# Earlier start of the feed-forward phase: shorter shared attention sweep, reordered tail steps on each engine, new PSUM places for the first feed-forward jobs

A Trainium2 kernel in raw Bass, reviewed for correctness before it was run.

## The reference

~~~python
import numpy as np
import jax
import jax.numpy as jnp
def _softmax(x, axis=-1):
    return jax.nn.softmax(x, axis=axis)
def _gelu(x):
    return jax.nn.gelu(x, approximate=True)
def _silu(x):
    return jax.nn.silu(x)
def _sigmoid(x):
    return jax.nn.sigmoid(x)
def _layernorm(x, axis=-1, eps=1e-05):
    m = jnp.mean(x, axis=axis, keepdims=True)
    v = jnp.var(x, axis=axis, keepdims=True)
    return (x - m) / jnp.sqrt(v + eps)
def _scatter_add(tgt, idx, src, axis=0):
    return tgt.at[idx].add(src)
def _segment_sum(src, seg, n):
    return jax.ops.segment_sum(src, seg, n)
kernel_name = 'mk_flamingo_gated_d1_seqx_r8_086304'
def setup_inputs(seed: int=0):
    np.random.seed(seed)
    _w = jnp.asarray
    def _rec_inputs():
        import jax
        import jax.numpy as jnp
        _rk = jax.random.key(seed)
        x = -0.0002928 + 1 * jax.random.normal(jax.random.fold_in(_rk, 1), (32, 64, 128), jnp.float32)
        _lenS = 64 - jax.random.randint(jax.random.fold_in(_rk, 7), (32,), 0, max(1, 64 // 4) + 1, jnp.int32)
        _lenS2 = 64 - jax.random.randint(jax.random.fold_in(_rk, 8), (32,), 0, max(1, 64 // 4) + 1, jnp.int32)
        _ctx_1024P = jax.random.normal(jax.random.fold_in(_rk, 11), (32, 16, 128), jnp.float32)
        _ctx_1024c = jax.random.dirichlet(jax.random.fold_in(_rk, 511), 0.3 * jnp.ones((16,), jnp.float32), (32, 64))
        _ctx_1024t = jnp.einsum('bsk,bkd->bsd', _ctx_1024c, _ctx_1024P)
        _ctx_1024t = _ctx_1024t * jax.lax.rsqrt(jnp.mean(jnp.square(_ctx_1024t)) + 1e-12) * 0.953939
        ctx_1024 = -1.39393e-06 + 0.999914 * (_ctx_1024t + 0.3 * jax.random.normal(jax.random.fold_in(_rk, 611), (32, 64, 128), jnp.float32))
        _g = jax.random.normal(jax.random.fold_in(_rk, 9001), (2, 1), jnp.float32)
        _g = jnp.sign(_g) * jnp.maximum(jnp.abs(_g), 1.0) + (_g == 0) * 1.0
        g_xattn = _g[0]
        g_ffn = _g[1]
        return (x, ctx_1024, g_xattn, g_ffn)
    x, ctx_1024, g_xattn, g_ffn = _rec_inputs()
    def _L0_xattn_setup():
        import jax, jax.numpy as jnp
        import numpy as np
        EMBED_DIM = 128
        NUM_HEADS = 16
        HEAD_DIM = EMBED_DIM // NUM_HEADS
        key = jax.random.key(seed)
        ks = jax.random.split(key, 11)
        B, S, D = (2, 256, EMBED_DIM)
        scale = 1.0 / np.sqrt(D)
        inp = {'query': jax.random.normal(ks[0], (B, S, D), jnp.float32), 'key': jax.random.normal(ks[1], (B, S, D), jnp.float32), 'value': jax.random.normal(ks[2], (B, S, D), jnp.float32), 'Wq': jax.random.normal(ks[3], (D, D), jnp.float32) * scale, 'bq': jnp.zeros((D,), jnp.float32), 'Wk': jax.random.normal(ks[4], (D, D), jnp.float32) * scale, 'bk': jnp.zeros((D,), jnp.float32), 'Wv': jax.random.normal(ks[5], (D, D), jnp.float32) * scale, 'bv': jnp.zeros((D,), jnp.float32), 'Wo': jax.random.normal(ks[6], (D, D), jnp.float32) * scale, 'bo': jnp.zeros((D,), jnp.float32)}
        return inp
    _L0_xattn_all = _L0_xattn_setup()
    _L0_xattn_in = {k: v for k, v in _L0_xattn_all.items() if k in ('Wq', 'bq', 'Wk', 'bk', 'Wv', 'bv', 'Wo', 'bo')}
    del _L0_xattn_all
    def _L0_ffn_setup():
        import jax, jax.numpy as jnp
        import numpy as np
        EPS = 1e-05
        HEADS = 8
        DIM_KEY = 128
        K = 16
        NUM_KEYS = 32
        key = jax.random.key(seed)
        ks = jax.random.split(key, 5)
        B, T, D = (1, 128, 128)
        x = jax.random.normal(ks[0], (B, T, D), dtype=jnp.float32)
        norm_w = jnp.ones((D,), dtype=jnp.float32)
        wq = jax.random.normal(ks[1], (D, DIM_KEY * HEADS * 2), dtype=jnp.float32) * 0.02
        keys = jax.random.normal(ks[2], (HEADS, NUM_KEYS, 2, DIM_KEY), dtype=jnp.float32) * 0.02
        expert_down = jax.random.normal(ks[3], (NUM_KEYS * NUM_KEYS, D), dtype=jnp.float32) * 0.02
        expert_up = jax.random.normal(ks[4], (NUM_KEYS * NUM_KEYS, D), dtype=jnp.float32) * 0.02
        return {'x': x, 'norm_w': norm_w, 'wq': wq, 'keys': keys, 'expert_down': expert_down, 'expert_up': expert_up}
    _L0_ffn_all = _L0_ffn_setup()
    _L0_ffn_in = {k: v for k, v in _L0_ffn_all.items() if k in ('norm_w', 'wq', 'keys', 'expert_down', 'expert_up')}
    del _L0_ffn_all
    return {'x': x, 'ctx_1024': ctx_1024, 'g_xattn': g_xattn, 'g_ffn': g_ffn, 'L0_xattn_Wq': _L0_xattn_in['Wq'], 'L0_xattn_bq': _L0_xattn_in['bq'], 'L0_xattn_Wk': _L0_xattn_in['Wk'], 'L0_xattn_bk': _L0_xattn_in['bk'], 'L0_xattn_Wv': _L0_xattn_in['Wv'], 'L0_xattn_bv': _L0_xattn_in['bv'], 'L0_xattn_Wo': _L0_xattn_in['Wo'], 'L0_xattn_bo': _L0_xattn_in['bo'], 'L0_ffn_norm_w': _L0_ffn_in['norm_w'], 'L0_ffn_wq': _L0_ffn_in['wq'], 'L0_ffn_keys': _L0_ffn_in['keys'], 'L0_ffn_expert_down': _L0_ffn_in['expert_down'], 'L0_ffn_expert_up': _L0_ffn_in['expert_up']}
def reference(x, ctx_1024, g_xattn, g_ffn, L0_xattn_Wq, L0_xattn_bq, L0_xattn_Wk, L0_xattn_bk, L0_xattn_Wv, L0_xattn_bv, L0_xattn_Wo, L0_xattn_bo, L0_ffn_norm_w, L0_ffn_wq, L0_ffn_keys, L0_ffn_expert_down, L0_ffn_expert_up):
    import jax
    import jax.numpy as jnp
    def _L0_xattn_ref(query, key, value, Wq, bq, Wk, bk, Wv, bv, Wo, bo):
        import jax, jax.numpy as jnp
        import numpy as np
        EMBED_DIM = 128
        NUM_HEADS = 16
        HEAD_DIM = EMBED_DIM // NUM_HEADS
        B, S, D = query.shape
        H, Hd = (NUM_HEADS, HEAD_DIM)
        def split_heads(x):
            return x.reshape(B, S, H, Hd).transpose(0, 2, 1, 3)
        Q = split_heads(query @ Wq.T + bq)
        K = split_heads(key @ Wk.T + bk)
        V = split_heads(value @ Wv.T + bv)
        scores = jnp.einsum('bhqd,bhkd->bhqk', Q, K) / np.sqrt(Hd).astype(jnp.float32)
        attn = jax.nn.softmax(scores, axis=-1)
        out = jnp.einsum('bhqk,bhkd->bhqd', attn, V)
        out = out.transpose(0, 2, 1, 3).reshape(B, S, D)
        return out @ Wo.T + bo
    def _L0_ffn_ref(x, norm_w, wq, keys, expert_down, expert_up):
        import jax, jax.numpy as jnp
        import numpy as np
        EPS = 1e-05
        HEADS = 8
        DIM_KEY = 128
        K = 16
        NUM_KEYS = 32
        B, T, D = x.shape
        inv = jax.lax.rsqrt(jnp.mean(x * x, axis=-1, keepdims=True) + EPS)
        x_norm = x * inv * norm_w
        q = (x_norm @ wq).reshape(B, T, HEADS, 2, DIM_KEY)
        sim = jnp.einsum('bthpd,hkpd->pbthk', q, keys)
        s1, i1 = jax.lax.top_k(sim[0], K)
        s2, i2 = jax.lax.top_k(sim[1], K)
        all_idx = (i1[..., :, None] * NUM_KEYS + i2[..., None, :]).reshape(B, T, HEADS, K * K)
        all_scores = (s1[..., :, None] + s2[..., None, :]).reshape(B, T, HEADS, K * K)
        final_scores, pk = jax.lax.top_k(all_scores, K)
        final_idx = jnp.take_along_axis(all_idx, pk, axis=-1)
        wd = expert_down[final_idx]
        wu = expert_up[final_idx]
        hidden = jnp.einsum('btd,bthkd->bthk', x_norm, wd)
        hidden = jax.nn.gelu(hidden, approximate=False)
        hidden = hidden * jax.nn.relu(final_scores)
        out = jnp.einsum('bthk,bthkd->btd', hidden, wu)
        return out
    x = x + jnp.tanh(g_xattn[0]) * _L0_xattn_ref(_layernorm(x, axis=-1), ctx_1024, ctx_1024, L0_xattn_Wq, L0_xattn_bq, L0_xattn_Wk, L0_xattn_bk, L0_xattn_Wv, L0_xattn_bv, L0_xattn_Wo, L0_xattn_bo)
    x = x + jnp.tanh(g_ffn[0]) * _L0_ffn_ref(_layernorm(x, axis=-1), L0_ffn_norm_w, L0_ffn_wq, L0_ffn_keys, L0_ffn_expert_down, L0_ffn_expert_up)
    return x
_drawn_inputs = setup_inputs
def setup_inputs(seed=0):
    import zlib
    import numpy as np
    out = dict(_drawn_inputs(seed))
    spreads = {'L0_xattn_bq': (0.0, 0.439),
     'L0_xattn_bk': (0.0, 0.8),
     'L0_xattn_bv': (0.0, 0.1),
     'L0_xattn_bo': (0.0, 0.1),
     'L0_ffn_norm_w': (1.0, 0.6)}
    factors = {'L0_ffn_wq': 8.0, 'L0_ffn_keys': 8.0, 'L0_ffn_expert_down': 8.0, 'L0_ffn_expert_up': 8.0}
    for name, (base, spread) in spreads.items():
        noise = np.random.default_rng([zlib.crc32(name.encode()), seed]).standard_normal(out[name].shape)
        drawn = base * np.exp(spread * noise) if base else spread * noise
        out[name] = jnp.asarray(drawn.astype(out[name].dtype))
    for name, factor in factors.items():
        out[name] = (out[name] * factor).astype(out[name].dtype)
    return out
~~~

## The kernel before

This version passed the check below.

Parts that the change does not touch are left out, as marked.

~~~python
from contextlib import ExitStack
import concourse.bass as bass
from concourse import mybir
ALU = mybir.AluOpType
ACT = mybir.ActivationFunctionType
AX = mybir.AxisListType
F32 = mybir.dt.float32
F32R = mybir.dt.float32r
P = 128
B, S = 32, 64
D = 128
T = B * S
TILES = T // P
PAIR = P // S
H = 16
HD = D // H
G = 2
HG = H // G
HP = H // 2
VW = HD + 1
FH = 8
K = 16
NK = 32
SIDES = 2
LISTS = FH * SIDES
E = NK * NK
EC = E // P
REACH = [K // (a + 1) for a in range(K)]
CAND = sum(REACH)
ADDED = (2, 4)
MASKED = tuple(h for h in range(FH) if h not in ADDED)
SUM_ORDER = (0, 1, 2, 3, 5, 4, 6, 7)
SUMS_LATER = 3
LOWEST = -3.0e38
BELOW = 1.0 - 2.0 ** -21
EPS = 1e-5
SCALE = float(HD) ** -0.5
def flamingo_kernel(nc, x, ctx_in, g_attn, g_ffn, wq, bq, wk, bk, wv, bv, wo, bo,
# ... lines 39 to 42 left out
    with ExitStack() as stack:
        def sb(name, shape, dt=F32):
            return stack.enter_context(nc.sbuf_tensor(name, shape, dt))
        def ps(name, shape, dt=F32):
            return stack.enter_context(nc.psum_tensor(name, shape, dt))
        def sem(name):
            return stack.enter_context(nc.semaphore(name))
# ... lines 50 to 125 left out
        filled = sem("filled")
        copied = sem("copied")
        setup_filled = sem("setup_filled")
        setup_copied = sem("setup_copied")
        setup_ready = sem("setup_ready")
        ffn_stats = sem("ffn_stats")
        ffn_stats_ready = sem("ffn_stats_ready")
        ffn_rstd_step = sem("ffn_rstd_step")
        ffn_rstd = sem("ffn_rstd")
        fn_ready = sem("fn_ready")
        parts_ready = sem("parts_ready")
        ranked = sem("ranked")
        cand_ready = sem("cand_ready")
        least_step = sem("least_step")
        least_ready = sem("least_ready")
        signed = sem("signed")
        base_ready = sem("base_ready")
        masked = sem("masked")
        put_together = sem("put_together")
        head_summed = sem("head_summed")
        y_ready = sem("y_ready")
        added = sem("added")
        FIRST_SLOTS = (1, 1, 2, 1, 1)
        FIRST = len(FIRST_SLOTS)
        BODY = ("S0", "S1", "hid", "S2", "split", "S3", "S4", "x", "S5", "S6", "sim", "S7")
        ABSENT = {TILES - 2: ("sim",), TILES - 1: ("sim", "split")}
        def job(t, kind):
            at = BODY.index(kind)
            if not isinstance(t, int):
                return t * len(BODY) + (FIRST + at)
            missing = sum(len(kinds) for body, kinds in ABSENT.items() if body < t)
            missing += sum(BODY.index(kind) < at for kind in ABSENT.get(t, ()))
            return FIRST + t * len(BODY) + at - missing
        def slot(t, kind):
            return (job(t, kind) if isinstance(t, int) else FIRST + BODY.index(kind)) % 3
        def summed(t, h):
            return t * FH + (SUM_ORDER.index(h) + 1)
        LAST_JOB = job(TILES, "S0")
        def turn_job(tile):
            return (0, 2)[tile] if isinstance(tile, int) and tile < 2 else job(tile - 2, "x")
        def sims_job(tile):
            return (1, 3)[tile] if isinstance(tile, int) and tile < 2 else job(tile - 2, "sim")
        def hidden_job(tile):
            return job(tile, "hid")
        def parts_job(tile):
            return 4 if isinstance(tile, int) and tile < 1 else job(tile - 1, "split")
        w_loaded = sem("w_loaded")
        consts_loaded = sem("consts_loaded")
# ... lines 174 to 195 left out
        max_ready = sem("max_ready")
        shift_done = sem("shift_done")
        exp_done = sem("exp_done")
        probs_transposed = sem("probs_transposed")
        probs_t_ready = sem("probs_t_ready")
        mixed = sem("mixed")
        rec_ready = sem("rec_ready")
# ... lines 203 to 208 left out
        N_W = 4 + 1
        N_CONSTS = 3 + 2 + 1
        GROUPS = (slice(0, 4), slice(4, TILES))
        FFN_GROUPS = (slice(0, TILES // 2), slice(TILES // 2, TILES))
        def attention_sweep(eng, step):
            for t in range(-1, 4):
                step(t, t // 2, t % 2)
            with eng.Fori(2, TILES // 2 - 2) as j:
                for b in range(2):
                    step(j * 2 + b, j, b)
            for t in range(TILES - 4, TILES - 1):
                step(t, t // 2, t % 2)
        def attention_tail(step, t):
            step(t, t // 2, t % 2)
        def has(t):
            return not isinstance(t, int) or 0 <= t < TILES
        def reused(eng, semaphore, t, per_tile=1):
            if not (isinstance(t, int) and t < 2):
                eng.wait_ge(semaphore, (t - 1) * per_tile)
        def emptied(eng, semaphore, t, per_tile=1):
            if not (isinstance(t, int) and t < 1):
                eng.wait_ge(semaphore, t * per_tile)
        def ffn_sweep(eng, step):
            for t in range(2):
                step(t, 0, t, t > 0, True, True)
            with eng.Fori(1, TILES // 2 - 1) as j:
                for b in range(2):
                    step(j * 2 + b, j, b, True, True, True)
            for t in range(TILES - 2, TILES):
                step(t, t // 2, t % 2, True, t + 1 < TILES, t + 2 < TILES)
        def at(buf, t):
            if isinstance(t, int):
                return buf[:, t, :]
            return buf[:, bass.ds(t, 1), :].rearrange("p a d -> p (a d)")
        STEPS = ("first", "struck", "second", "candidates", "best first", "best struck", "best second")
        POOL_WIDTHS = [width for width in sorted(set(REACH)) if width == 1 or width > 4]
# ... lines 245 to 255 left out
        TURNED = [keys_sb[:, n // SIDES, n % SIDES, :] for n in range(2 * SIDES)]
        TURNED += [stage[:, n, :] for n in range(LISTS)]
        TURNED += [down_sb[:, n, :] for n in range(EC)]
        SETUP_JOBS = len(TURNED) // 4 + 1
# ... lines 260 to 262 left out
        def _(sp):
# ... lines 264 to 272 left out
            sp.dma_start(bo_rows[:, :], bo.rearrange("(a d) -> a d", a=1).broadcast_to([P, D])).then_inc(consts_loaded, 16)
            sp.dma_start(keys_sb[:, :, :, :], keys.rearrange("(g h) k s c -> (h k) g s c", g=FH * NK // P)).then_inc(ffn_loaded, 16)
            sp.dma_start(stage[:, :, :], wq_ffn.rearrange("d (n c) -> d n c", c=P)).then_inc(ffn_loaded, 16)
            sp.dma_start(norm_col[:, :], norm_w.rearrange("(d a) -> d a", a=1)).then_inc(ffn_loaded, 16)
# ... lines 277 to 294 left out
        def _(pool):
            pool.memset(minus_half[:, :], -0.5).then_inc(pool_step, 1)
            pool.wait_ge(consts_loaded, 16 * N_CONSTS)
            for b in range(2):
                for s in range(PAIR):
                    pool.tensor_copy(v_blocks[b][:, s, :, HD], value_mask[:, :]).then_inc(ones_ready, 1)
            def reciprocal_std(n):
                tiles = GROUPS[n]
                pool.wait_ge(stats_ready, n + 1)
                pool.tensor_scalar(rstd[:, tiles], mean_var[:, tiles, 1], EPS, None, ALU.add).then_inc(rstd_step, 1)
                pool.wait_ge(rstd_step, n + 1)
                pool.tensor_tensor(rstd[:, tiles], rstd[:, tiles], minus_half[:, tiles], ALU.pow).then_inc(rstd_ready, 1)
            pool.wait_ge(pool_step, 1)
            reciprocal_std(0)
            pool.wait_ge(gate_ready, 1)
            pool.tensor_tensor(bo_rows[:, :], bo_rows[:, :], gate[:, 0:1].broadcast_to([P, D]), ALU.mult
                               ).then_inc(pool_step, 1)
            def add_bias(n):
                tiles = slice(n * TILES // 2, (n + 1) * TILES // 2)
                pool.tensor_tensor(x_biased[:, tiles, :], x_all[:, tiles, :],
                                   bo_rows[:, :].rearrange("p (a d) -> p a d", a=1).broadcast_to([P, TILES // 2, D]),
                                   ALU.add).then_inc(xb_ready, 1)
            def mask_keys(t, b):
                pool.wait_ge(qk_ready, (t + 1) * 2)
                reused(pool, scored, t)
                pool.tensor_tensor(
                    k_masked[b][:, :, :, :],
                    k_t[b][:, :].rearrange("p (s a k) -> p s a k", s=PAIR, a=1).broadcast_to([P, PAIR, HG, S]),
                    head_mask[:, :].rearrange("p (a h c) -> p a h c", a=1, c=1).broadcast_to([P, PAIR, HG, S]),
                    ALU.mult).then_inc(k_masked_ready, 1)
            mask_keys(0, 0)
            reciprocal_std(1)
            pool.wait_ge(pool_step, 2)
            def step(t, half, b):
                if has(t + 2):
                    mask_keys(t + 2, b)
                if isinstance(t, int) and t in (0, 1):
                    add_bias(t)
            attention_sweep(pool, step)
            def ffn_reciprocal(n):
                tiles, done = FFN_GROUPS[n], 3 * n
                pool.wait_ge(ffn_stats_ready, n + 1)
                pool.tensor_scalar(ffn_scale[:, tiles], ffn_mean_var[:, tiles, 1], 1.0 + EPS, EPS * EPS, ALU.mult, ALU.add
                                   ).then_inc(ffn_rstd_step, 1)
                pool.wait_ge(ffn_rstd_step, done + 1)
                pool.tensor_tensor(ffn_scale[:, tiles], ffn_scale[:, tiles], minus_half[:, tiles], ALU.pow
                                   ).then_inc(ffn_rstd_step, 1)
                pool.wait_ge(ffn_rstd_step, done + 2)
                pool.tensor_tensor(ffn_shift[:, tiles], ffn_mean_var[:, tiles, 0], ffn_scale[:, tiles], ALU.mult
                                   ).then_inc(ffn_rstd_step, 1)
                pool.wait_ge(ffn_rstd_step, done + 3)
                pool.tensor_scalar(ffn_shift[:, tiles], ffn_shift[:, tiles], -1.0, None, ALU.mult).then_inc(ffn_rstd, 1)
            def split(t, b):
                pool.wait_ge(copied, sims_job(t) + 1)
                if not (isinstance(t, int) and t < 2):
                    pool.wait_ge(copied, parts_job(t - 2) + 1)
                flat = sims[b][:, :, :]
                hi = parts[b][:, :, :, 0, :].rearrange("p h s k -> p (h s) k")
                lo = parts[b][:, :, :, 1, :].rearrange("p h s k -> p (h s) k")
                pool.tensor_tensor(lo, flat, hi, ALU.subtract).then_inc(parts_ready, 1)
            def add_input(t, half, b):
                pool.wait_ge(copied, (LAST_JOB if isinstance(t, int) and t == TILES - 1 else job(t + 1, "x")) + 1)
                if not (isinstance(t, int) and t < 2):
                    pool.wait_ge(stored[b], half * 16)
                pool.tensor_tensor(result[b][:, :], ffn_y[b][:, :], at(x2_all, t), ALU.add).then_inc(added, 1)
            def candidates(t):
                pool.wait_ge(ranked, t * len(STEPS) + (STEPS.index("second") + 1))
                add_ranks(pool, POOL_WIDTHS).then_inc(cand_ready, 1)
            def put_scores(t, n):
                h = ADDED[n]
                pool.wait_ge(base_ready, t * len(ADDED) + (n + 1))
                pool.tensor_tensor(excess[h], excess[h], base[n][:, :], ALU.add).then_inc(put_together, 1)
            ffn_reciprocal(0)
            split(0, 0)
            candidates(0)
            ffn_reciprocal(1)
            def ffn_step(t, half, b, prev, next1, next2):
                if next1:
                    split(t + 1, 1 - b)
                put_scores(t, 0)
                if next1:
                    candidates(t + 1)
# ... lines 377 to 382 left out
        def _(act):
# ... lines 384 to 390 left out
            act.wait_ge(w_transposed, 1)
            act.copy(weights_t[:, 0:3, :], ps_qk[:, 0:3, :]).then_inc(w_ready, 1)
            act.wait_ge(gate_ready, 1)
            act.activation(weights_t[:, 3, :], ps_qk[:, 3, :], ACT.Copy, scale=gate[:, 0:1]).then_inc(w_ready, 1)
            def copy_xc(t, b):
                act.wait_ge(xc_transposed, t + 1)
                reused(act, projected, t)
                reused(act, values_projected, t)
                act.copy(x_t[b][:, :], x_t_ps).then_inc(xc_ready, 1)
                act.copy(ctx_t[b][:, :, :, :],
                         ctx_t_ps.rearrange("p (s a k) -> p s a k", s=PAIR, a=1)
                         .broadcast_to([P, PAIR, 2, S])).then_inc(xc_ready, 1)
            def copy_qk(t, b):
                act.wait_ge(projected, t + 1)
                reused(act, scored, t)
                reused(act, k_masked_ready, t)
                act.activation(q_t[b][:, :], ps_qk[:, 0, :], ACT.Identity, bias=bias_cols[:, 0:1]).then_inc(qk_ready, 1)
                act.activation(k_t[b][:, :], ps_qk[:, 1, :], ACT.Identity, bias=bias_cols[:, 1:2]).then_inc(qk_ready, 1)
            def exponents(t, b):
                act.wait_ge(shift_done, t + 1)
                reused(act, probs_transposed, t)
                act.activation(probs[b][:, :], shifted[b][:, :], ACT.Exp, scale=SCALE).then_inc(exp_done, 1)
# ... lines 413 to 417 left out
            def copy_probs(t, b):
                act.wait_ge(probs_transposed, t + 1)
                reused(act, mixed, t)
                act.copy(probs_t[b][:, :, :], probs_t_ps[:, :, :]).then_inc(probs_t_ready, 1)
            copy_xc(0, 0)
            copy_xc(1, 1)
# ... lines 424 to 426 left out
            for n in range(SETUP_JOBS):
                act.wait_ge(setup_filled, n + 1)
                bank = setup_banks[n % 2]
                if n < 5:
                    target = keys_t[:, :, :] if n == 0 else wq_t[:, 4 * n - 4:4 * n, :]
                    act.copy(target.rearrange("p n c -> p (n c)"), bank).then_inc(setup_copied, 1)
                else:
                    target = down_t[:, 4 * n - 20:4 * n - 16, :].rearrange("p n c -> p (n c)") if n < 7 else key_w[:, :]
                    act.activation(target, bank, ACT.Copy, scale=norm_col[:, 0:1]).then_inc(setup_copied, 1)
            def step(t, half, b):
                if has(t + 2):
                    copy_qk(t + 2, b)
# ... lines 439 to 444 left out
                if has(t):
                    copy_probs(t, b)
                if isinstance(t, int) and t == 3:
                    act.wait_ge(up_loaded, 32)
                    act.copy(select[:, :], mix_y[:, :, :].rearrange("p n c -> p (n c)")).then_inc(setup_ready, 1)
            def normalise_ffn(t, b):
                if not (isinstance(t, int) and t < 2):
                    act.wait_ge(filled, turn_job(t - 2) + 1)
                bias, scale = (v[:, t:t + 1] if isinstance(t, int) else v[:, bass.ds(t, 1)] for v in (ffn_shift, ffn_scale))
                act.activation(fn[b][:, :], at(x2_all, t), ACT.Identity, bias=bias, scale=scale).then_inc(fn_ready, 1)
            attention_sweep(act, step)
            act.wait_ge(ffn_rstd, 1)
            normalise_ffn(0, 0)
            normalise_ffn(1, 1)
            attention_tail(step, TILES - 1)
            def copy_turned(t, b, n):
                if not (isinstance(t, int) and t < 2):
                    act.wait_ge(filled, hidden_job(t - 2) + 1)
                act.copy(fn_t[b][:, :], ring[n][:, 0:P]).then_inc(copied, 1)
            def copy_sims(t, b, n):
                act.wait_ge(filled, sims_job(t) + 1)
                if not (isinstance(t, int) and t < 2):
                    act.wait_ge(least_ready, t - 1)
                    act.wait_ge(parts_ready, t - 1)
                    act.wait_ge(filled, parts_job(t - 2) + 1)
                act.copy(parts[b][:, :, :, 0, :].rearrange("p h s k -> p (h s) k").bitcast(F32R),
                         ring[n][:, 0:LISTS * NK].rearrange("p (n k) -> p n k", k=NK))
                act.copy(sims[b][:, :, :].rearrange("p n k -> p (n k)"), ring[n][:, 0:LISTS * NK]).then_inc(copied, 1)
            def gelu(t, b, n):
                act.wait_ge(filled, hidden_job(t) + 1)
                if not (isinstance(t, int) and t < 2):
                    act.wait_ge(y_ready, t - 1)
                act.activation(hidden[b][:, :], ring[n], ACT.Gelu).then_inc(copied, 1)
            def copy_parts(t, b, n):
                act.wait_ge(filled, parts_job(t) + 1)
                if not (isinstance(t, int) and t < 2):
                    act.wait_ge(filled, job(t - 2, "S7") + 1)
                act.copy(parts_t[b][:, :, :].rearrange("p n t -> p (n t)"), ring[n]).then_inc(copied, 1)
            def copy_excess(t, h, b):
                act.wait_ge(filled, job(t, f"S{h}") + 1)
                if h == ADDED[0]:
                    act.wait_ge(least_ready, t + 1)
                if not (isinstance(t, int) and t < 1):
                    act.wait_ge(head_summed, summed(t - 1, h))
                if h in ADDED:
                    act.activation(excess[h], ring[slot(t, f"S{h}")], ACT.Relu, bias=least_neg[b][:, h:h + 1]
                                   ).then_inc(copied, 1)
                else:
                    act.activation(excess[h], ring[slot(t, f"S{h}")], ACT.Relu).then_inc(copied, 1)
            def sign_excess(t, n):
                act.wait_ge(copied, job(t, f"S{ADDED[n]}") + 1)
                if not (isinstance(t, int) and t < 1):
                    act.wait_ge(put_together, (t - 1) * len(ADDED) + (n + 1))
                act.activation(base[n][:, :], excess[ADDED[n]], ACT.Sign).then_inc(signed, 1)
            def scale_base(t, n, b):
                act.wait_ge(signed, t * len(ADDED) + (n + 1))
                act.activation(base[n][:, :], base[n][:, :], ACT.Copy, scale=least[b][:, ADDED[n]:ADDED[n] + 1]
                               ).then_inc(base_ready, 1)
            for t in range(2):
                act.wait_ge(filled, turn_job(t) + 1)
                copy_turned(t, t, FIRST_SLOTS[turn_job(t)])
                copy_sims(t, t, FIRST_SLOTS[sims_job(t)])
                attention_tail(step, TILES + t)
            copy_parts(0, 0, FIRST_SLOTS[parts_job(0)])
            act.wait_ge(ffn_rstd, 2)
            def ffn_step(t, half, b, prev, next1, next2):
                if next2:
                    normalise_ffn(t + 2, b)
                copy_excess(t, 0, b)
                copy_excess(t, 1, b)
                gelu(t, b, slot(t, "hid"))
                copy_excess(t, 2, b)
                if next1:
                    copy_parts(t + 1, 1 - b, slot(t, "split"))
                sign_excess(t, 0)
                copy_excess(t, 3, b)
                scale_base(t, 0, b)
                copy_excess(t, 4, b)
                act.wait_ge(filled, job(t, "x") + 1)
                if prev:
                    if not (isinstance(t, int) and t < 3):
                        act.wait_ge(added, t - 2)
                    y = act.copy(ffn_y[1 - b][:, :], ring[slot(t, "x")][:, 512:512 + D])
                    if not next2:
                        y.then_inc(copied, 1)
                if next2:
                    copy_turned(t + 2, b, slot(t, "x"))
                sign_excess(t, 1)
                copy_excess(t, 5, b)
                scale_base(t, 1, b)
                copy_excess(t, 6, b)
                if next2:
                    copy_sims(t + 2, b, slot(t, "sim"))
                copy_excess(t, 7, b)
            ffn_sweep(act, ffn_step)
            act.wait_ge(filled, LAST_JOB + 1)
            act.wait_ge(added, TILES - 2)
            act.copy(ffn_y[(TILES - 1) % 2][:, :], ring[(LAST_JOB) % 3][:, 512:512 + D]).then_inc(copied, 1)
        @block.vector
        def _(dve):
            for b in range(2):
                dve.memset(v_blocks[b][:, :, :, 0:HD], 0.0).then_inc(ones_ready, 1)
            def statistics(n):
                tiles = range(TILES)[GROUPS[n]]
                dve.wait_ge(x_loaded[n], 16)
                for t in tiles:
                    dve.bn_stats(stats[:, t, :], x_all[:, t, :]).then_inc(stats_step, 1)
                dve.wait_ge(stats_step, tiles[-1] + 1)
                for t in tiles:
                    last = dve.bn_aggr(mean_var[:, t, :], stats[:, t, :])
                last.then_inc(stats_ready, 1)
                dve.wait_ge(stats_ready, n + 1)
            def normalise(t, b):
                reused(dve, xc_transposed, t)
                mean = at(mean_var, t)[:, 0:1]
                scale = rstd[:, t:t + 1] if isinstance(t, int) else rstd[:, bass.ds(t, 1)]
                dve.tensor_scalar(xn[b][:, :], at(x_all, t), mean, scale, ALU.subtract, ALU.mult
                                  ).then_inc(xn_ready, 1)
            def block_values(t, b):
                dve.wait_ge(values_projected, t + 1)
                reused(dve, mixed, t)
                dve.tensor_tensor(
                    v_blocks[b][:, :, :, 0:HD],
                    ps_v[:, 0:PAIR, :].rearrange("p s (h e) -> p s h e", h=H),
                    value_mask[:, :].rearrange("p (a h c) -> p a h c", a=1, c=1).broadcast_to([P, PAIR, H, HD]),
                    ALU.mult).then_inc(v_ready, 1)
            def shift(t, b):
                dve.wait_ge(scored, t + 1)
# ... lines 573 to 576 left out
                dve.tensor_tensor(
                    shifted[b][:, :].rearrange("p (g h k) -> p g h k", g=G, h=HG),
                    scores_ps[:, :, :].rearrange("p g (h k) -> p g h k", h=HG),
                    row_max[:, :].rearrange("p (g h a) -> p g h a", g=G, a=1).broadcast_to([P, G, HG, S]),
                    ALU.subtract).then_inc(shift_done, 1)
            def divide(t, b):
                dve.wait_ge(mixed, t + 1)
# ... lines 584 to 587 left out
                dve.tensor_tensor(mixed_sb[b][:, :].rearrange("p (h e) -> p h e", h=H), mix[:, :, 0:HD],
                                  row_rec[:, :].rearrange("p (h a) -> p h a", a=1).broadcast_to([P, H, HD]),
                                  ALU.mult).then_inc(mixed_ready, 1)
            def residual(t):
                dve.wait_ge(attn_out, t + 1)
                dve.tensor_tensor(at(x2_all, t), y_ps, at(x_biased, t), ALU.add).then_inc(x2_ready, 1)
            def ffn_statistics(t):
                dve.wait_ge(x2_ready, t + 1)
                stats_t = stats[:, t, :] if isinstance(t, int) else stats[:, bass.ds(t, 1), :].rearrange("p a d -> p (a d)")
                dve.bn_stats(stats_t, at(x2_all, t)).then_inc(ffn_stats, 1)
            def ffn_aggregate(n):
                tiles = range(TILES)[FFN_GROUPS[n]]
                dve.wait_ge(ffn_stats, tiles[-1] + 1)
                for t in tiles:
                    last = dve.bn_aggr(ffn_mean_var[:, t, :], stats[:, t, :])
                last.then_inc(ffn_stats_ready, 1)
            statistics(0)
            dve.wait_ge(rstd_ready, 1)
            for t in range(3):
                normalise(t, t % 2)
            statistics(1)
            dve.wait_ge(ones_ready, 2 + 2 * PAIR)
            def step(t, half, b):
                if has(t - 2):
                    divide(t - 2, b)
                if has(t - 3):
                    dve.wait_ge(attn_out, t - 2)
                if has(t):
                    block_values(t, b)
                if has(t - 3):
                    if isinstance(t, int) and t == 3:
                        dve.wait_ge(xb_ready, 2)
                    residual(t - 3)
                if has(t + 1):
                    shift(t + 1, 1 - b)
                if has(t - 4):
                    ffn_statistics(t - 4)
                if isinstance(t, int) and t == 3:
                    dve.wait_ge(up_loaded, 32)
                    dve.tensor_scalar(up_sb[:, :, :], up_sb[:, :, :], gate[:, 1:2], None, ALU.mult).then_inc(setup_ready, 1)
                if isinstance(t, int) and t == 4 + TILES // 2:
                    ffn_aggregate(0)
                if isinstance(t, int) and t == 0:
                    dve.wait_ge(rstd_ready, 2)
                if has(t + 4):
                    normalise(t + 4, b)
            attention_sweep(dve, step)
            attention_tail(step, TILES - 1)
            def step_done(t, name):
                dve.wait_ge(ranked, t * len(STEPS) + (STEPS.index(name) + 1))
            def rank_first(b):
                for n in range(LISTS):
                    last = dve.max(top[:, n, 0:8], sims[b][:, n, :])
                last.then_inc(ranked, 1)
            def rank_strike(b):
                for n in range(LISTS):
                    last = dve.match_replace(struck[:, n, :], top[:, n, 0:8], sims[b][:, n, :], LOWEST)
                last.then_inc(ranked, 1)
            def rank_second():
                for n in range(LISTS):
                    last = dve.max(top[:, n, 8:16], struck[:, n, :])
                last.then_inc(ranked, 1)
# ... lines 650 to 663 left out
            def least_score(t, b):
                if not (isinstance(t, int) and t < 2):
                    dve.wait_ge(copied, job(t - 2, "S7") + 1)
                dve.tensor_scalar(least[b][:, :], best[:, :, K - 1], BELOW, 0.0, ALU.mult, ALU.max).then_inc(least_step, 1)
                dve.wait_ge(least_step, t + 1)
                dve.tensor_scalar(least_neg[b][:, :], least[b][:, :], -1.0, None, ALU.mult).then_inc(least_ready, 1)
            def mask_scores(t, h, b):
                dve.wait_ge(copied, job(t, f"S{h}") + 1)
                dve.scalar_tensor_tensor(out=excess[h], in0=excess[h], scalar=least[b][:, h:h + 1], in1=excess[h],
                                         op0=ALU.is_ge, op1=ALU.mult).then_inc(masked, 1)
            def weigh(t, b):
                dve.wait_ge(head_summed, (t + 1) * FH)
                dve.wait_ge(copied, hidden_job(t) + 1)
                if not (isinstance(t, int) and t < 1):
                    dve.wait_ge(filled, job(t, "x") + 1)
                dve.tensor_tensor(mix_y[:, :, :].rearrange("p n t -> p (n t)"), mix_w_ps, hidden[b][:, :], ALU.mult
                                  ).then_inc(y_ready, 1)
            dve.wait_ge(copied, sims_job(0) + 1)
            rank_first(0)
            attention_tail(step, TILES)
# ... lines 684 to 701 left out
            least_score(0, 0)
            dve.wait_ge(copied, sims_job(1) + 1)
            def ffn_step(t, half, b, prev, next1, next2):
                if next1:
# ... lines 706 to 734 left out
                if next2:
                    dve.wait_ge(copied, sims_job(t + 2) + 1)
                mask_scores(t, 7, b)
                if next1:
# ... lines 739 to 744 left out
        def _(pe):
# ... lines 746 to 798 left out
            for n in range(SETUP_JOBS):
# ... lines 800 to 812 left out
                mm.then_inc(setup_filled, 1)
            def step(t, half, b):
                if has(t + 1):
                    pe.wait_ge(k_masked_ready, t + 2)
                    if not (isinstance(t, int) and t < 0):
                        pe.wait_ge(shift_done, t + 1)
                if has(t + 2):
                    project(t + 2, b)
                if has(t + 1):
                    score(t + 1, 1 - b)
                if has(t - 2):
                    pe.wait_ge(xc_ready, t * 2 + 6 if has(t + 2) else TILES * 2)
                    transpose_mixed(t - 2, b)
                if isinstance(t, int) and t == 0:
                    pe.wait_ge(setup_copied, SETUP_JOBS)
                if has(t):
                    pe.wait_ge(exp_done, t + 1)
                    emptied(pe, probs_t_ready, t)
                if has(t - 1):
                    pe.wait_ge(probs_t_ready, t)
                    pe.wait_ge(v_ready, t)
                    emptied(pe, mixed_ready, t - 1)
# ... lines 835 to 838 left out
                    project_values(t + 1, 1 - b)
                if has(t - 2):
                    output(t - 2, b)
                if has(t + 3):
                    if not has(t - 2):
                        pe.wait_ge(xc_ready, (t + 3) * 2)
                    transpose_xc(t + 3, half + 1 + b, 1 - b)
                turn_and_mix(t, b, range(HP // 2, HP))
            attention_sweep(pe, step)
            def first_slot(n):
                place = FIRST_SLOTS[n]
                if place in FIRST_SLOTS[:n]:
                    pe.wait_ge(copied, n - FIRST_SLOTS[:n][::-1].index(place))
                return ring[place]
            attention_tail(step, TILES - 1)
            pe.wait_ge(shift_done, TILES)
            def ring_free(n):
                pe.wait_ge(copied, n - 2)
            def turn_input(t, b, target):
                pe.wait_ge(fn_ready, t + 1)
                pe.transpose(target[:, 0:P], fn[b][:, :], ident[:, :]).then_inc(filled, 1)
            def similarities(t, b, target):
                pe.wait_ge(copied, turn_job(t) + 1)
                pe.matmul(target[:, 0:LISTS * NK], fn_t[b][:, :], key_w[:, :], start=True, stop=True).then_inc(filled, 1)
            def experts(t, b, n):
                pe.wait_ge(copied, turn_job(t) + 1)
                for c in range(EC):
                    mm = pe.matmul(ring[n][:, c * P:(c + 1) * P], down_t[:, c, :], fn_t[b][:, :], start=True, stop=True)
                mm.then_inc(filled, 1)
            def turn_parts(t, b, target):
                pe.wait_ge(parts_ready, t + 1)
                for h in range(FH):
# ... lines 871 to 873 left out
            def pair_scores(t, h, b):
                ring_free(job(t, f"S{h}"))
                if h == 0:
                    pe.wait_ge(copied, parts_job(t) + 1)
                for half in range(2):
                    cols = slice(half * 512, half * 512 + 512)
                    mm = pe.matmul(ring[slot(t, f"S{h}")][:, cols], parts_t[b][:, h, :], select[:, cols], start=True, stop=True)
                mm.then_inc(filled, 1)
            def sum_head(t, h):
                if h in ADDED:
                    pe.wait_ge(put_together, t * len(ADDED) + (ADDED.index(h) + 1))
                else:
                    pe.wait_ge(masked, t * len(MASKED) + (MASKED.index(h) + 1))
                if h == SUM_ORDER[0] and not (isinstance(t, int) and t < 1):
                    pe.wait_ge(y_ready, t)
                for c in range(EC):
                    first = h == SUM_ORDER[0] and c % 4 == 0
                    mm = pe.matmul(mix_w_ps[:, c * P:(c + 1) * P], excess[h][:, c * P:(c + 1) * P], ident[:, :],
                                   is_transpose=True, start=first, stop=(h == SUM_ORDER[-1] and c % 4 == 3),
                                   skip_group_check=True)
                mm.then_inc(head_summed, 1)
            def ffn_out(t, n):
                pe.wait_ge(y_ready, t + 1)
                for c in range(EC):
                    mm = pe.matmul(ring[n][:, 512:512 + D], mix_y[:, c, :], up_sb[:, c, :], start=(c == 0), stop=(c == EC - 1))
                return mm
            for t in range(2):
                turn_input(t, t, first_slot(turn_job(t)))
                similarities(t, t, first_slot(sims_job(t)))
                attention_tail(step, TILES + t)
                if t == 0:
                    pe.wait_ge(probs_t_ready, TILES)
            turn_parts(0, 0, first_slot(parts_job(0)))
            attention_tail(step, TILES + 2)
            pe.wait_ge(x2_ready, TILES)
            pe.wait_ge(setup_ready, 2)
            def ffn_step(t, half, b, prev, next1, next2):
                for h in range(SUMS_LATER):
                    if h == 2:
                        ring_free(job(t, "hid"))
                        experts(t, b, slot(t, "hid"))
                    pair_scores(t, h, b)
                    if prev:
                        sum_head(t - 1, SUM_ORDER[FH - SUMS_LATER + h])
                if next1:
                    ring_free(job(t, "split"))
                    turn_parts(t + 1, 1 - b, ring[slot(t, "split")])
                pair_scores(t, 3, b)
                pair_scores(t, 4, b)
                sum_head(t, SUM_ORDER[0])
                ring_free(job(t, "x"))
                if prev:
                    mm = ffn_out(t - 1, slot(t, "x"))
                    if not next2:
                        mm.then_inc(filled, 1)
                if next2:
                    turn_input(t + 2, b, ring[slot(t, "x")])
                pair_scores(t, 5, b)
                sum_head(t, SUM_ORDER[1])
# ... lines 933 to 945 left out
def kernel(x, ctx_1024, g_xattn, g_ffn, L0_xattn_Wq, L0_xattn_bq, L0_xattn_Wk, L0_xattn_bk, L0_xattn_Wv,
# ... lines 947 to 964 left out
    for name, a in arrays.items():
        a = np.ascontiguousarray(a)
        feeds[f"in_{name}"] = a
        args.append(nc.dram_tensor(f"in_{name}", a.shape, mybir.dt.from_np(a.dtype), kind="ExternalInput").ap())
    args.append(nc.dram_tensor("out_x", x.shape, F32, kind="ExternalOutput").ap())
# ... lines 970 to 972 left out
~~~

## The change

The change overlaps the end of the attention pipeline with the start of the feed-forward phase. The shared sweep now ends at tile step 12, so the remaining attention steps can be placed by hand between the first input turns and similarity products. Those first four jobs move to a single PSUM bank (`banks[:, 1, :]`) that is free once the last query and key projections have been copied. The first half of the feed-forward statistics and its reciprocal root move forward, so that `fn` for tiles 0 and 1 is ready in time.

~~~diff
--- before.py
+++ after.py
@@ -144,10 +144,10 @@
         put_together = sem("put_together")
         head_summed = sem("head_summed")
         y_ready = sem("y_ready")
         added = sem("added")
-        FIRST_SLOTS = (1, 1, 2, 1, 1)
-        FIRST = len(FIRST_SLOTS)
+        first_places = [banks[:, 1, :]] * 4 + [ring[1]]
+        FIRST = len(first_places)
         BODY = ("S0", "S1", "hid", "S2", "split", "S3", "S4", "x", "S5", "S6", "sim", "S7")
         ABSENT = {TILES - 2: ("sim",), TILES - 1: ("sim", "split")}
         def job(t, kind):
             at = BODY.index(kind)
@@ -215,10 +215,9 @@
                 step(t, t // 2, t % 2)
             with eng.Fori(2, TILES // 2 - 2) as j:
                 for b in range(2):
                     step(j * 2 + b, j, b)
-            for t in range(TILES - 4, TILES - 1):
-                step(t, t // 2, t % 2)
+            step(TILES - 4, TILES // 2 - 2, 0)
         def attention_tail(step, t):
             step(t, t // 2, t % 2)
         def has(t):
             return not isinstance(t, int) or 0 <= t < TILES
@@ -313,8 +312,21 @@
                 tiles = slice(n * TILES // 2, (n + 1) * TILES // 2)
                 pool.tensor_tensor(x_biased[:, tiles, :], x_all[:, tiles, :],
                                    bo_rows[:, :].rearrange("p (a d) -> p a d", a=1).broadcast_to([P, TILES // 2, D]),
                                    ALU.add).then_inc(xb_ready, 1)
+            def ffn_reciprocal(n):
+                tiles, done = FFN_GROUPS[n], 3 * n
+                pool.wait_ge(ffn_stats_ready, n + 1)
+                pool.tensor_scalar(ffn_scale[:, tiles], ffn_mean_var[:, tiles, 1], 1.0 + EPS, EPS * EPS, ALU.mult, ALU.add
+                                   ).then_inc(ffn_rstd_step, 1)
+                pool.wait_ge(ffn_rstd_step, done + 1)
+                pool.tensor_tensor(ffn_scale[:, tiles], ffn_scale[:, tiles], minus_half[:, tiles], ALU.pow
+                                   ).then_inc(ffn_rstd_step, 1)
+                pool.wait_ge(ffn_rstd_step, done + 2)
+                pool.tensor_tensor(ffn_shift[:, tiles], ffn_mean_var[:, tiles, 0], ffn_scale[:, tiles], ALU.mult
+                                   ).then_inc(ffn_rstd_step, 1)
+                pool.wait_ge(ffn_rstd_step, done + 3)
+                pool.tensor_scalar(ffn_shift[:, tiles], ffn_shift[:, tiles], -1.0, None, ALU.mult).then_inc(ffn_rstd, 1)
             def mask_keys(t, b):
                 pool.wait_ge(qk_ready, (t + 1) * 2)
                 reused(pool, scored, t)
                 pool.tensor_tensor(
@@ -329,22 +341,12 @@
                 if has(t + 2):
                     mask_keys(t + 2, b)
                 if isinstance(t, int) and t in (0, 1):
                     add_bias(t)
+                if isinstance(t, int) and t == TILES - 4:
+                    ffn_reciprocal(0)
             attention_sweep(pool, step)
-            def ffn_reciprocal(n):
-                tiles, done = FFN_GROUPS[n], 3 * n
-                pool.wait_ge(ffn_stats_ready, n + 1)
-                pool.tensor_scalar(ffn_scale[:, tiles], ffn_mean_var[:, tiles, 1], 1.0 + EPS, EPS * EPS, ALU.mult, ALU.add
-                                   ).then_inc(ffn_rstd_step, 1)
-                pool.wait_ge(ffn_rstd_step, done + 1)
-                pool.tensor_tensor(ffn_scale[:, tiles], ffn_scale[:, tiles], minus_half[:, tiles], ALU.pow
-                                   ).then_inc(ffn_rstd_step, 1)
-                pool.wait_ge(ffn_rstd_step, done + 2)
-                pool.tensor_tensor(ffn_shift[:, tiles], ffn_mean_var[:, tiles, 0], ffn_scale[:, tiles], ALU.mult
-                                   ).then_inc(ffn_rstd_step, 1)
-                pool.wait_ge(ffn_rstd_step, done + 3)
-                pool.tensor_scalar(ffn_shift[:, tiles], ffn_shift[:, tiles], -1.0, None, ALU.mult).then_inc(ffn_rstd, 1)
+            attention_tail(step, TILES - 3)
             def split(t, b):
                 pool.wait_ge(copied, sims_job(t) + 1)
                 if not (isinstance(t, int) and t < 2):
                     pool.wait_ge(copied, parts_job(t - 2) + 1)
@@ -363,9 +365,8 @@
             def put_scores(t, n):
                 h = ADDED[n]
                 pool.wait_ge(base_ready, t * len(ADDED) + (n + 1))
                 pool.tensor_tensor(excess[h], excess[h], base[n][:, :], ALU.add).then_inc(put_together, 1)
-            ffn_reciprocal(0)
             split(0, 0)
             candidates(0)
             ffn_reciprocal(1)
             def ffn_step(t, half, b, prev, next1, next2):
@@ -455,32 +456,32 @@
             attention_sweep(act, step)
             act.wait_ge(ffn_rstd, 1)
             normalise_ffn(0, 0)
             normalise_ffn(1, 1)
-            attention_tail(step, TILES - 1)
-            def copy_turned(t, b, n):
+            attention_tail(step, TILES - 3)
+            def copy_turned(t, b, source):
                 if not (isinstance(t, int) and t < 2):
                     act.wait_ge(filled, hidden_job(t - 2) + 1)
-                act.copy(fn_t[b][:, :], ring[n][:, 0:P]).then_inc(copied, 1)
-            def copy_sims(t, b, n):
+                act.copy(fn_t[b][:, :], source[:, 0:P]).then_inc(copied, 1)
+            def copy_sims(t, b, source):
                 act.wait_ge(filled, sims_job(t) + 1)
                 if not (isinstance(t, int) and t < 2):
                     act.wait_ge(least_ready, t - 1)
                     act.wait_ge(parts_ready, t - 1)
                     act.wait_ge(filled, parts_job(t - 2) + 1)
                 act.copy(parts[b][:, :, :, 0, :].rearrange("p h s k -> p (h s) k").bitcast(F32R),
-                         ring[n][:, 0:LISTS * NK].rearrange("p (n k) -> p n k", k=NK))
-                act.copy(sims[b][:, :, :].rearrange("p n k -> p (n k)"), ring[n][:, 0:LISTS * NK]).then_inc(copied, 1)
+                         source[:, 0:LISTS * NK].rearrange("p (n k) -> p n k", k=NK))
+                act.copy(sims[b][:, :, :].rearrange("p n k -> p (n k)"), source[:, 0:LISTS * NK]).then_inc(copied, 1)
             def gelu(t, b, n):
                 act.wait_ge(filled, hidden_job(t) + 1)
                 if not (isinstance(t, int) and t < 2):
                     act.wait_ge(y_ready, t - 1)
                 act.activation(hidden[b][:, :], ring[n], ACT.Gelu).then_inc(copied, 1)
-            def copy_parts(t, b, n):
+            def copy_parts(t, b, source):
                 act.wait_ge(filled, parts_job(t) + 1)
                 if not (isinstance(t, int) and t < 2):
                     act.wait_ge(filled, job(t - 2, "S7") + 1)
-                act.copy(parts_t[b][:, :, :].rearrange("p n t -> p (n t)"), ring[n]).then_inc(copied, 1)
+                act.copy(parts_t[b][:, :, :].rearrange("p n t -> p (n t)"), source).then_inc(copied, 1)
             def copy_excess(t, h, b):
                 act.wait_ge(filled, job(t, f"S{h}") + 1)
                 if h == ADDED[0]:
                     act.wait_ge(least_ready, t + 1)
@@ -501,12 +502,13 @@
                 act.activation(base[n][:, :], base[n][:, :], ACT.Copy, scale=least[b][:, ADDED[n]:ADDED[n] + 1]
                                ).then_inc(base_ready, 1)
             for t in range(2):
                 act.wait_ge(filled, turn_job(t) + 1)
-                copy_turned(t, t, FIRST_SLOTS[turn_job(t)])
-                copy_sims(t, t, FIRST_SLOTS[sims_job(t)])
-                attention_tail(step, TILES + t)
-            copy_parts(0, 0, FIRST_SLOTS[parts_job(0)])
+                copy_turned(t, t, first_places[turn_job(t)])
+                attention_tail(step, TILES - 2 + 2 * t)
+                copy_sims(t, t, first_places[sims_job(t)])
+                attention_tail(step, TILES - 1 + 2 * t)
+            copy_parts(0, 0, first_places[parts_job(0)])
             act.wait_ge(ffn_rstd, 2)
             def ffn_step(t, half, b, prev, next1, next2):
                 if next2:
                     normalise_ffn(t + 2, b)
@@ -514,9 +516,9 @@
                 copy_excess(t, 1, b)
                 gelu(t, b, slot(t, "hid"))
                 copy_excess(t, 2, b)
                 if next1:
-                    copy_parts(t + 1, 1 - b, slot(t, "split"))
+                    copy_parts(t + 1, 1 - b, ring[slot(t, "split")])
                 sign_excess(t, 0)
                 copy_excess(t, 3, b)
                 scale_base(t, 0, b)
                 copy_excess(t, 4, b)
@@ -527,15 +529,15 @@
                     y = act.copy(ffn_y[1 - b][:, :], ring[slot(t, "x")][:, 512:512 + D])
                     if not next2:
                         y.then_inc(copied, 1)
                 if next2:
-                    copy_turned(t + 2, b, slot(t, "x"))
+                    copy_turned(t + 2, b, ring[slot(t, "x")])
                 sign_excess(t, 1)
                 copy_excess(t, 5, b)
                 scale_base(t, 1, b)
                 copy_excess(t, 6, b)
                 if next2:
-                    copy_sims(t + 2, b, slot(t, "sim"))
+                    copy_sims(t + 2, b, ring[slot(t, "sim")])
                 copy_excess(t, 7, b)
             ffn_sweep(act, ffn_step)
             act.wait_ge(filled, LAST_JOB + 1)
             act.wait_ge(added, TILES - 2)
@@ -607,8 +609,10 @@
                 normalise(t, t % 2)
             statistics(1)
             dve.wait_ge(ones_ready, 2 + 2 * PAIR)
             def step(t, half, b):
+                if isinstance(t, int) and t == TILES - 4:
+                    ffn_aggregate(0)
                 if has(t - 2):
                     divide(t - 2, b)
                 if has(t - 3):
                     dve.wait_ge(attn_out, t - 2)
@@ -624,10 +628,8 @@
                     ffn_statistics(t - 4)
                 if isinstance(t, int) and t == 3:
                     dve.wait_ge(up_loaded, 32)
                     dve.tensor_scalar(up_sb[:, :, :], up_sb[:, :, :], gate[:, 1:2], None, ALU.mult).then_inc(setup_ready, 1)
-                if isinstance(t, int) and t == 4 + TILES // 2:
-                    ffn_aggregate(0)
                 if isinstance(t, int) and t == 0:
                     dve.wait_ge(rstd_ready, 2)
                 if has(t + 4):
                     normalise(t + 4, b)
@@ -844,15 +846,10 @@
                         pe.wait_ge(xc_ready, (t + 3) * 2)
                     transpose_xc(t + 3, half + 1 + b, 1 - b)
                 turn_and_mix(t, b, range(HP // 2, HP))
             attention_sweep(pe, step)
-            def first_slot(n):
-                place = FIRST_SLOTS[n]
-                if place in FIRST_SLOTS[:n]:
-                    pe.wait_ge(copied, n - FIRST_SLOTS[:n][::-1].index(place))
-                return ring[place]
-            attention_tail(step, TILES - 1)
-            pe.wait_ge(shift_done, TILES)
+            attention_tail(step, TILES - 3)
+            pe.wait_ge(qk_ready, TILES * 2)
             def ring_free(n):
                 pe.wait_ge(copied, n - 2)
             def turn_input(t, b, target):
                 pe.wait_ge(fn_ready, t + 1)
@@ -897,17 +894,19 @@
                 for c in range(EC):
                     mm = pe.matmul(ring[n][:, 512:512 + D], mix_y[:, c, :], up_sb[:, c, :], start=(c == 0), stop=(c == EC - 1))
                 return mm
             for t in range(2):
-                turn_input(t, t, first_slot(turn_job(t)))
-                similarities(t, t, first_slot(sims_job(t)))
-                attention_tail(step, TILES + t)
-                if t == 0:
-                    pe.wait_ge(probs_t_ready, TILES)
-            turn_parts(0, 0, first_slot(parts_job(0)))
+                if t > 0:
+                    pe.wait_ge(copied, turn_job(t))
+                turn_input(t, t, first_places[turn_job(t)])
+                attention_tail(step, TILES - 2 + 2 * t)
+                similarities(t, t, first_places[sims_job(t)])
+                attention_tail(step, TILES - 1 + 2 * t)
+            turn_parts(0, 0, first_places[parts_job(0)])
             attention_tail(step, TILES + 2)
             pe.wait_ge(x2_ready, TILES)
             pe.wait_ge(setup_ready, 2)
+            pe.wait_ge(probs_t_ready, TILES)
             def ffn_step(t, half, b, prev, next1, next2):
                 for h in range(SUMS_LATER):
                     if h == 2:
                         ring_free(job(t, "hid"))
~~~

## The check

The check is the build for the chip, then a run in the instruction-level simulator with its race detector on. The run must end, and the outputs must be finite and agree with the reference within bounds. The ways it can end:

A. it passes
B. a data race: two accesses to the same memory (SBUF, PSUM or DRAM) that nothing orders, a PSUM bank conflict among them
C. a semaphore race: a wait that different increments can meet, or an increment or clear that is not ordered with a wait and can change what the wait sees
D. deadlock or hang: instructions wait on each other for ever, whether the build finds the cycle, the simulator stops, or the run times out
E. NaN or inf turns up in an output or on the way
F. wrong values: finite, but they differ from the reference by more than the check allows
G. a read of memory that was never written or still holds another tile's data, or an access out of bounds
H. the build refuses the kernel: no space, an operand or instruction that the hardware rules do not allow, or a check of the builder such as low-precision accumulation
I. the chip stops the program with an error

## The review, before the run

TILES is 16. The old `attention_sweep` ran steps -1..3, then 4..11 in the loop, then 12, 13 and 14. The new one ends with `step(TILES - 4, TILES // 2 - 2, 0)`, which is step 12. Every engine that calls it must now supply steps 13 and 14 itself where they do work.

**Steps per engine after the change**
- Pool: sweep to 12, then `attention_tail(step, TILES - 3)`. Step 13 does `mask_keys(15)`; step 14 would be empty because `has(16)` is false. Complete.
- ACT: sweep to 12, tail 13, then 14, 15, 16, 17 through `TILES - 2 + 2 * t` and `TILES - 1 + 2 * t`. Complete.
- PE: sweep to 12, tail 13, then 14 to 17, then `TILES + 2`. Complete.
- DVE: the hunks touch only the place of `ffn_aggregate(0)`. After `attention_sweep(dve, step)` the next line is still `attention_tail(step, TILES - 1)`. The hunk offsets (+2 on both sides of this area) leave no room for an added line. DVE goes from step 12 straight to step 15.

The DVE hand-over is the place that deserves the least trust. Steps 13 and 14 held `divide(11)`, `divide(12)`, `block_values(13)`, `block_values(14)`, `residual(10)`, `residual(11)`, `shift(14)`, `shift(15)` and two `ffn_statistics`.

**Counts after DVE step 12**
- `mixed_ready`: `divide(0..10)`, so 11.
- `v_ready`: `block_values(0..12)`, so 13.
- `shift_done`: `shift(0..13)`, so 14.

**PE step 13.** `shift_done >= 14` is met. `k_masked_ready >= 15` is met by `mask_keys(14)` at Pool step 12. For tile 12, `emptied(pe, mixed_ready, t - 1)` needs `mixed_ready >= 12`, which is `divide(11)`. `transpose_mixed(11)`, earlier in the step, consumes that same result. The count stays at 11, so PE stops. `mixed` stands at 12, because PE step 12 finished tile 11.

**DVE step 15.** Its first work is `divide(13)`, which opens with `dve.wait_ge(mixed, t + 1)`, that is 14. Tiles 12 and 13 are mixed in PE steps 13 and 14, behind the PE stop. DVE waits for PE, and PE waits for a divide that DVE's program no longer contains. ACT then starves, perhaps on `shift_done` or `probs_transposed`, and Pool at `split(0, 0)` on `copied`. No engine can move. The omitted DVE ranking lines existed before and are unchanged, so they do not supply steps 13 and 14.

**Other points checked**
- `ffn_aggregate(0)` at the head of step 12 needs `ffn_stats >= 8`. `ffn_statistics(7)` runs in step 11. Safe.
- Pool's `ffn_reciprocal(0)` in step 12 follows `mask_keys(14)` and waits for `ffn_stats_ready`. Its chain counts 1, 2, 3 are unchanged. Safe.
- `normalise_ffn(0)` and `(1)` are behind `ffn_rstd >= 1`, which follows the statistics of tiles 0..7. Safe.
- `first_places`: jobs 0 to 3 share one bank. `similarities` waits for `copied >= turn_job + 1`; the second turn waits for `copied >= 2`. Each earlier job is evacuated first. The switch from the attention use is guarded by `qk_ready >= 32`.
- The removed `shift_done >= 16` wait is implied by `exp_done >= 16` at PE step 15, before `turn_parts`. `probs_t_ready >= 16` still precedes the ring's use in `ffn_step`.
- FIRST remains 5, so job numbers and slots in the loop do not move. Job 7 (slot 1) waits for `copied >= 5`, which covers job 4 in `ring[1]`.
- The views read through the new `source` arguments have the same shapes as before. Numerics are unchanged.

No unordered access appears before the stop: DVE step 15 waits before it touches `mix`, and PE never reaches the new bank places. The run halts with all engines waiting and no output produced.

Chances: A 2, B 2, C 1, D 93, E 0.5, F 0.5, G 0.5, H 0.5, I 0.
Forecast: D

## The result

The version deadlocked.

~~~text
DeadlockException: Deadlock detected!
simulate(): machine quiescent with 20 timeline(s) still parked — deadlock:
  core 0 I-1337: parked on SemWait { wait: SyncWait { sync_type: semaphore, id: 155, ant_name: Some("mixed"), wait_mode: sem_ge_imm, wait_value: Some(14), wait_reg: None }, receive_overhead_ns: 7 }
  core 0 I-1339: parked on DeviceAcquire { device: Engine { engine: DVE, component: WAIT_STAGE }, role: OTHER, parts: DeviceParts { mask: 65535, mode: 0 } }
  core 0 I-203: parked on SemWait { wait: SyncWait { sync_type: semaphore, id: 103, ant_name: Some("copied"), wait_mode: sem_ge_imm, wait_value: Some(2), wait_reg: None }, receive_overhead_ns: 35 }
  core 0 I-205: parked on DeviceAcquire { device: Engine { engine: Pool, component: WAIT_STAGE }, role: OTHER, parts: DeviceParts { mask: 65535, mode: 0 } }
  core 0 I-206: parked on DeviceAcquire { device: Engine { engine: Pool, component: WAIT_STAGE }, role: OTHER, parts: DeviceParts { mask: 65535, mode: 0 } }
  core 0 I-207: parked on DeviceAcquire { device: Engine { engine: Pool, component: WAIT_STAGE }, role: OTHER, parts: DeviceParts { mask: 65535, mode: 0 } }
  core 0 I-208: parked on DeviceAcquire { device: Engine { engine: Pool, component: WAIT_STAGE }, role: OTHER, parts: DeviceParts { mask: 65535, mode: 0 } }
  core 0 I-210: parked on DeviceAcquire { device: Engine { engine: Pool, component: WAIT_STAGE }, role: OTHER, parts: DeviceParts { mask: 65535, mode: 0 } }
  core 0 I-212: parked on DeviceAcquire { device: Engine { engine: Pool, component: WAIT_STAGE }, role: OTHER, parts: DeviceParts { mask: 65535, mode: 0 } }
  core 0 I-214: parked on DeviceAcquire { device: Engine { engine: Pool, component: WAIT_STAGE }, role: OTHER, parts: DeviceParts { mask: 65535, mode: 0 } }
  core 0 I-216: parked on DeviceAcquire { device: Engine { engine: Pool, component: WAIT_STAGE }, role: OTHER, parts: DeviceParts { mask: 65535, mode: 0 } }
  core 0 I-223: parked on DeviceAcquire { device: Engine { engine: Pool, component: ISSUE_QUEUE }, role: OTHER, parts: DeviceParts { mask: 65535, mode: 0 } }
  core 0 I-2580: parked on DeviceAcquire { device: Engine { engine: PE, component: WAIT_STAGE }, role: OTHER, parts: DeviceParts { mask: 65535, mode: 0 } }
  core 0 I-2580: parked on SemWait { wait: SyncWait { sync_type: semaphore, id: 157, ant_name: Some("mixed_ready"), wait_mode: sem_ge_imm, wait_value: Some(12), wait_reg: None }, receive_overhead_ns: 29 }
  core 0 I-2584: parked on DeviceAcquire { device: Engine { engine: PE, component: WAIT_
~~~

## The repair

A later version passed the same check. Against the failing version:

~~~diff
--- before.py
+++ after.py
@@ -628,19 +628,20 @@
                     ffn_statistics(t - 4)
                 if isinstance(t, int) and t == 3:
                     dve.wait_ge(up_loaded, 32)
                     dve.tensor_scalar(up_sb[:, :, :], up_sb[:, :, :], gate[:, 1:2], None, ALU.mult).then_inc(setup_ready, 1)
                 if isinstance(t, int) and t == 0:
                     dve.wait_ge(rstd_ready, 2)
                 if has(t + 4):
                     normalise(t + 4, b)
             attention_sweep(dve, step)
-            attention_tail(step, TILES - 1)
+            for t in range(TILES - 3, TILES):
+                attention_tail(step, t)
             def step_done(t, name):
                 dve.wait_ge(ranked, t * len(STEPS) + (STEPS.index(name) + 1))
             def rank_first(b):
                 for n in range(LISTS):
                     last = dve.max(top[:, n, 0:8], sims[b][:, n, :])
                 last.then_inc(ranked, 1)
             def rank_strike(b):
                 for n in range(LISTS):
                     last = dve.match_replace(struck[:, n, :], top[:, n, 0:8], sims[b][:, n, :], LOWEST)
~~~

## Why

**The fault.** TILES is 16 (2048 rows over 128 partitions). The old `attention_sweep` ended with `for t in range(TILES - 4, TILES - 1):`, which is steps 12, 13 and 14. The new one ends with `step(TILES - 4, TILES // 2 - 2, 0)`, step 12 alone. Every engine that calls it now has to place its own steps 13 and 14. Pool adds step 13, and its step 14 would be empty. After the sweep ACT runs 13 to 17 and PE 13 to 18. DVE is left with `attention_sweep(dve, step)` followed by `attention_tail(step, TILES - 1)`, so it goes from step 12 to step 15.

**Code order.** On DVE, step 12 runs `divide(10)`. Then comes the gap where `divide(11)` and `divide(12)` stood, and then step 15, whose first work is `divide(13)`. On PE, step 13 stands after the sweep, and step 14 stands later, after `turn_input(0, ...)`.

**Arithmetic.** Each divide adds one to `mixed_ready`. After DVE step 12 the divides of tiles 0 to 10 have run, so the count is 11. In PE step 13, `emptied(pe, mixed_ready, t - 1)` waits for 12. The tool shows a wait for the same count: `Some("mixed_ready")` with `wait_value: Some(12)`, parked under PE as I-2580.

DVE meanwhile enters `divide(13)`, where `dve.wait_ge(mixed, t + 1)` asks for 14. That is the `Some("mixed")` wait with `wait_value: Some(14)`, I-1337. By the kernel's schedule tile 12 is mixed in PE step 13 and tile 13 in step 14, both behind PE's stop.

So PE waits for an increment whose own instruction no longer exists. The next divide in DVE's program, which would also raise the count to 12, stands behind a wait that PE must satisfy. Neither can move.

Pool's wait on `copied` for 2 is `split(0, 0)`, with `sims_job(0) + 1` = 2. It is a consequence: PE has not reached `turn_input`, so none of the feed-forward jobs has been filled.

**The repair.** It replaces the single DVE tail with `for t in range(TILES - 3, TILES):` around `attention_tail(step, t)`, that is, steps 13, 14 and 15. This brings back `divide(11)`, `divide(12)`, `block_values(13)` and `(14)`, `residual(10)` and `(11)`, `shift(14)` and `(15)`, and `ffn_statistics(9)` and `(10)`. The missing work is done again, so this is a cure; no wait was loosened.

The printed repair changes nothing else. The new bank for the first jobs, the moved `ffn_aggregate(0)` and `ffn_reciprocal(0)`, the `source` arguments and PE's changed waits all stand in the version that passed. They have no part in the fault.

**Not settled.** The bodies of `transpose_mixed` and `turn_and_mix` are left out. PE's parked instruction may therefore be a wait inside `transpose_mixed(11)`, which would also ask for 12; the step is 13 either way. The tool text is cut off before any ACT line, so where ACT stopped is not shown.

## On a chip

It would very likely hang on a chip too, since the code's own semaphore waits can never be met, whatever the timing. The Trainium skill's page "Debugging Trainium Hangs" names an unsatisfiable set of semaphore waits as a cause of kernel hangs and gives the execution timeout as their end; no chip run was made.

## The review in hindsight

The review was right, and its mechanism matches the tool's message in both values. The deciding step was to list, engine by engine, which steps each one runs after the shared sweep was shortened, and then to read DVE's unchanged line: "DVE goes from step 12 straight to step 15." Counting `mixed_ready` to 11 and setting it against PE's wait for 12 turned the omission into a deadlock. Working out that `divide(13)` waits for 14 also closed the other possibility, that a later divide would supply the count and the run would go on to wrong values.

It gave ACT's stop as "`shift_done` or `probs_transposed`", which the cut-off tool text neither confirms nor refutes. Its verdicts of safe on the bank reuse, the moved statistics and the reciprocal fit the later version, which passed with those lines unchanged.

## What to carry to other kernels

When a loop helper shared by several engines gives up some of its trips, list for every caller the trips it runs afterwards, including callers whose own lines the change does not touch. Then set the count that each semaphore between those engines has reached where the trips stop against the consumer's next wait on it. A producer that skips trips can still hold a later increment that would make up the count, so check whether that increment stands behind a wait that only the stalled consumer can meet, with instructions after its own stop: if it does, the program hangs.
